# A change to a kernel

A Trainium2 kernel in raw Bass. Each change is traced through the code before it is run; then its result is given, and at the end why.

## The inputs

From the reference program:

~~~python
kernel_name = 'mk_cond_resid_d2_seqx_r8_1b612b'
_drawn_inputs = setup_inputs
def setup_inputs(seed: int=0):
    np.random.seed(seed)
    _w = jnp.asarray
    def _rec_inputs():
        import jax
        import jax.numpy as jnp
        _rk = jax.random.key(seed)
        x = -0.000125 + 0.9999 * jax.random.normal(jax.random.fold_in(_rk, 1), (64, 32, 512), jnp.float32)
        _lenS = 32 - jax.random.randint(jax.random.fold_in(_rk, 7), (64,), 0, max(1, 32 // 4) + 1, jnp.int32)
        _lenS2 = 32 - jax.random.randint(jax.random.fold_in(_rk, 8), (64,), 0, max(1, 32 // 4) + 1, jnp.int32)
        condB_codebook = -0.0625 + 0.715345 * jax.random.normal(jax.random.fold_in(_rk, 11), (64,), jnp.float32)
        itok_B_0_15 = jax.random.randint(jax.random.fold_in(_rk, 12), (64,), 0, 16, jnp.int32)
        return (x, condB_codebook, itok_B_0_15)
    x, condB_codebook, itok_B_0_15 = _rec_inputs()
    def _L0_cond_setup():
        import jax, jax.numpy as jnp
        import numpy as np
        GROUP = 128
        LORA_ALPHA = 32.0
        LORA_RANK = 64
        key = jax.random.key(seed)
        k1, k2, k3, k4 = jax.random.split(key, 4)
        O, I = (512, 512)
        x = jax.random.normal(k1, (4, 256, I), dtype=jnp.float32)
        weight = jax.random.normal(k2, (O, I), dtype=jnp.float32) * 0.02
        wg = weight.reshape(O, I // GROUP, GROUP)
        scale_log = jnp.log(jnp.clip(jnp.max(jnp.abs(wg), axis=2, keepdims=True), 1e-05))
        codebook = jnp.array([-1.0, -0.25, 0.0, 1.0], dtype=jnp.float32)
        lora_A = jax.random.normal(k3, (LORA_RANK, I), dtype=jnp.float32) * 0.02
        lora_B = jax.random.normal(k4, (O, LORA_RANK), dtype=jnp.float32) * 0.02
        return {'x': x, 'weight': weight, 'scale_log': scale_log, 'codebook': codebook, 'lora_A': lora_A, 'lora_B': lora_B}
    _L0_cond_all = _L0_cond_setup()
    _L0_cond_in = {k: v for k, v in _L0_cond_all.items() if k in ('weight', 'scale_log', 'lora_A', 'lora_B')}
    del _L0_cond_all
    def _L1_cond_setup():
        import jax, jax.numpy as jnp
        import numpy as np
        B, C, T = (64, 32, 512)
        S, D = (16, 32)
        key = jax.random.key(seed)
        k1, k2, k3 = jax.random.split(key, 3)
        x = jax.random.normal(k1, (B, C, T), dtype=jnp.float32)
        condition = jax.random.randint(k2, (B,), 0, S, dtype=jnp.int64)
        bound = float(np.sqrt(6.0 / C))
        weights = jax.random.uniform(k3, (S, C, D), dtype=jnp.float32, minval=-bound, maxval=bound)
        return {'x': x, 'condition': condition, 'weights': weights}
    _L1_cond_all = _L1_cond_setup()
    _L1_cond_in = {k: v for k, v in _L1_cond_all.items() if k in ('weights',)}
    del _L1_cond_all
    return {'x': x, 'condB_codebook': condB_codebook, 'itok_B_0_15': itok_B_0_15, 'L0_cond_weight': _L0_cond_in['weight'], 'L0_cond_scale_log': _L0_cond_in['scale_log'], 'L0_cond_lora_A': _L0_cond_in['lora_A'], 'L0_cond_lora_B': _L0_cond_in['lora_B'], 'L1_cond_weights': _L1_cond_in['weights']}
def setup_inputs(seed=0):
    import zlib
    import numpy as np
    out = dict(_drawn_inputs(seed))
    spreads = {}
    factors = {}
    for name, (base, spread) in spreads.items():
        noise = np.random.default_rng([zlib.crc32(name.encode()), seed]).standard_normal(out[name].shape)
        drawn = base * np.exp(spread * noise) if base else spread * noise
        out[name] = jnp.asarray(drawn.astype(out[name].dtype))
    for name, factor in factors.items():
        out[name] = (out[name] * factor).astype(out[name].dtype)
    return out
~~~

## The kernel

This version passes the check below.

~~~python
from contextlib import ExitStack
import concourse.bass as bass
from concourse import mybir
ALU = mybir.AluOpType
ACT = mybir.ActivationFunctionType
F32 = mybir.dt.float32
F32R = mybir.dt.float32r
I32 = mybir.dt.int32
AX_X = mybir.AxisListType.X
P = 128
BIG = 1.5e38
SLOTS = 8
LORA_SCALE = 32.0 / 64.0
LOG2E = 1.4426950408889634
LN2_HI = 0.693359375
LN2_LO = -2.12194440e-4
ROUND = 1.5 * 2.0 ** 23 + 127.0
EXP_COEFFS = [1 / 5040.0, 1 / 720.0, 1 / 120.0, 1 / 24.0, 1 / 6.0, 0.5, 1.0]
def build(nc, x, codebook, tokens, weight, scale_log, lora_a, lora_b, experts, out):
    B, C, T = x.shape
    O, I = weight.shape
    R = lora_a.shape[0]
    L = codebook.shape[0]
    G = scale_log.shape[1]
    NE = experts.shape[0]
    PB = P // C
    RT = B * C // P
    OC = O // P
    IC = I // P
    HALVES = 2
    HO = O // HALVES
    UH = OC // HALVES
    NB_OUT = 3
    STORES = ((4, 4, 4, 4), (4, 4, 4, 2, 1, 1))
    LT = 2
    SHARED_SLOT = SLOTS - 1
    POOL_ADD_AT = (9,11,13)
    POOL_SLOTS = (4, 3)
    PE_UNITS = 1
    KEEP_WARM = (8,0)
    WARM_UP = 10
    Z_FIRST = (15,0,1)
    EARLY = sum(Z_FIRST)
    LATE_HIGH = 11
    TURN_AT = (12,13)
    assert G == IC and T == I and L == 64
    x_rows = x.rearrange("b c t -> (b c) t").rearrange("(r p) t -> p r t", p=P)
    out_rows = out.rearrange("b c t -> (b c) t").rearrange("(r p) t -> p r t", p=P)
    picked_dram = nc.dram_tensor("picked_dram", (B, C * C), F32, kind="Internal").ap()
    with ExitStack() as ctx:
        def sb(name, shape, dt=F32):
            return ctx.enter_context(nc.sbuf_tensor(name, shape, dt))
        def bank(name, shape):
            return ctx.enter_context(nc.psum_tensor(name, shape, F32))
        def sem(name):
            return ctx.enter_context(nc.semaphore(name))
        x_sb = sb("x_sb", [P, RT, T])
        w_sb = sb("w_sb", [P, OC, I])
        la_sb = sb("la_sb", [R, I])
        lb_sb = sb("lb_sb", [P, OC, R])
        slog = sb("slog", [P, OC, G])
        cb_raw = sb("cb_raw", [P, L])
        tok_sb = sb("tok_sb", [B, 1], I32)
        picked = sb("picked", [B, C * C])
        blocks = sb("blocks", [P, RT, P])
        ident = sb("ident", [P, P])
        cb = sb("cb", [P, L])
        half_cb = sb("half_cb", [P, L])
        cbmax = sb("cbmax", [P, 2])
        tree = sb("tree", [P, L + 1])
        used = sb("used", [P, L])
        unused = sb("unused", [P, L])
        level = sb("level", [P, L])
        held = sb("held", [P, L + 1])
        step = sb("step", [P, L])
        step_up = sb("step_up", [P, L])
        key = sb("key", [P, L])
        match = sb("match", [P, SLOTS, L])
        junk = sb("junk", [P, L])
        top = sb("top", [P, SLOTS])
        top_step = sb("top_step", [P, SLOTS])
        base = sb("base", [P, 1])
        count = sb("count", [P, 1])
        count_i = sb("count_i", [P, 1], I32)
        warm_sb = sb("warm_sb", [P, 1])
        NSC = OC * G
        e_x = sb("e_x", [P, NSC])
        e_t = sb("e_t", [P, NSC])
        e_k = sb("e_k", [P, NSC])
        e_r = sb("e_r", [P, NSC])
        e_2k = sb("e_2k", [P, NSC])
        e_p = sb("e_p", [P, 2, NSC])
        scale = sb("scale", [P, OC, G])
        rscale = sb("rscale", [P, OC, G])
        scale_diag = sb("scale_diag", [P, PE_UNITS, G, P])
        lora_sb = sb("lora_sb", [P, I])
        HI = UH * I
        lbt = sb("lbt", [R, O])
        norm = sb("norm", [P, HI])
        jump = sb("jump", [P, SLOTS, HI])
        acc = sb("acc", [P, HI])
        diff = acc
        quant = w_sb
        m_hi = sb("m_hi", [P, IC, O], F32R)
        m_lo = sb("m_lo", [P, IC, O], F32R)
        z_hi = sb("z_hi", [P, RT, IC, P], F32R)
        z_lo = sb("z_lo", [P, RT, IC, P], F32R)
        z_sb = x_sb
        out_sb = x_sb
        delta_ps = bank("delta_ps", [P, UH, I])
        turn_ps = bank("turn_ps", [P, IC, P])
        z_ps = [bank(f"z_ps{i}", [P, IC, P]) for i in range(2)]
        out_ps = bank("out_ps", [P, NB_OUT, 512])
        out_bank = [out_ps[:, k].rearrange("p (i n) -> p i n", i=IC) for k in range(NB_OUT)]
        turn_bank = [turn_ps[:], out_bank[2], turn_ps[:], z_ps[0][:]]
        early_z = [z_ps[0][:], z_ps[1][:], out_bank[0], out_bank[1]]
        def pool_adds(h, s):
            return h * POOL_SLOTS[0] + s - 1
        def z_bank_no(r):
            return r % (4 if r < EARLY else 2)
        lora_in = sem("lora_in")
        slog_in = sem("slog_in")
        cb_in = sem("cb_in")
        tok_in = sem("tok_in")
        w_in = [sem(f"w_in{u}") for u in range(OC)]
        XD = RT // LT
        x_in = [sem(f"x_in{i}") for i in range(XD)]
        picked_in = sem("picked_in")
        gather_started = sem("gather_started")
        blocks_clear = sem("blocks_clear")
        picked_ready = sem("picked_ready")
        pool_step = sem("pool_step")
        ident_ready = sem("ident_ready")
        blocks_ready = sem("blocks_ready")
        lbt_turned = sem("lbt_turned")
        lbt_ready = sem("lbt_ready")
        delta_ready = sem("delta_ready")
        delta_used = sem("delta_used")
        lora_saved = sem("lora_saved")
        picked_out = sem("picked_out")
        scale_ready = sem("scale_ready")
        scale_diag_ready = sem("scale_diag_ready")
        top_matched = sem("top_matched")
        top_step_picked = sem("top_step_picked")
        jump_ready = sem("jump_ready")
        pool_sum_ready = sem("pool_sum_ready")
        quant_ready = sem("quant_ready")
        warm = sem("warm")
        z_copied = sem("z_copied")
        turned = sem("turned")
        m_hi_ready = sem("m_hi_ready")
        m_lo_ready = sem("m_lo_ready")
        z_ready = sem("z_ready")
        z_hi_ready = sem("z_hi_ready")
        z_lo_ready = sem("z_lo_ready")
        out_ready = sem("out_ready")
        out_copied = sem("out_copied")
        stored = sem("stored")
        dve_step = sem("dve_step")
        search_step = sem("search_step")
        block = ctx.enter_context(nc.Block())
        @block.sync
        def _(sp):
            sp.dma_start(tok_sb[:], tokens.rearrange("(b o) -> b o", o=1)).then_inc(tok_in, 16)
            sp.dma_start(slog[:], scale_log.rearrange("(u p) g one -> p u (g one)", p=P)).then_inc(slog_in, 16)
            sp.dma_start(lb_sb[:], lora_b.rearrange("(u p) r -> p u r", p=P)).then_inc(lora_in, 16)
            sp.dma_start(la_sb[:], lora_a).then_inc(lora_in, 16)
            def load_w(u):
                sp.dma_start(w_sb[:, u], weight[u * P:(u + 1) * P]).then_inc(w_in[u], 16)
            def load_x(i):
                rows = slice(i * LT, (i + 1) * LT)
                sp.dma_start(x_sb[:, rows], x_rows[:, rows]).then_inc(x_in[i], 16)
            sp.wait_ge(gather_started, 1)
            load_w(0)
            load_w(1)
            sp.wait_ge(picked_ready, 1)
            sp.dma_start(picked_dram, picked[:]).then_inc(picked_out, 16)
            load_x(0)
            sp.wait_ge(picked_out, 16)
            sp.wait_ge(blocks_clear, 1)
            for q in range(PB):
                sp.dma_start(blocks[q * C:(q + 1) * C, :, q * C:(q + 1) * C],
                             picked_dram.rearrange("(r q) (c d) -> q c r d", q=PB, c=C)[q]
                             ).then_inc(blocks_ready, 16)
            for i in range(1, XD):
                load_x(i)
                if i == XD // 2:
                    load_w(2)
                    load_w(3)
            sent = 0
            for h in range(HALVES):
                r = 0
                for k in STORES[h]:
                    sent += 1
                    sp.wait_ge(out_copied, h * RT + r + k)
                    sp.dma_start(out_rows[:, r:r + k, h * HO:(h + 1) * HO],
                                 out_sb[:, r:r + k, h * HO:(h + 1) * HO]).then_inc(stored, 16)
                    r += k
            sp.wait_ge(stored, 16 * sent)
        @block.gpsimd
        def _(pool):
            nc.gpsimd.memset(ident[:], 0.0).then_inc(pool_step, 1)
            pool.wait_ge(pool_step, 1)
            nc.gpsimd.affine_select(out=ident[:], in_=ident[:], compare_op=ALU.not_equal, fill=1.0, base=0,
                                    pattern=[[-1, P]], channel_multiplier=1).then_inc(ident_ready, 1)
            pool.wait_ge(tok_in, 16)
            nc.gpsimd.indirect_dma_start(picked[:], None, experts.rearrange("e c d -> e (c d)"),
                                         bass.IndirectOffsetOnAxis(ap=tok_sb[:, 0:1], axis=0),
                                         engine_sem=gather_started).then_inc(picked_in, 16)
            nc.gpsimd.memset(blocks[:], 0.0).then_inc(blocks_clear, 1)
            pool.wait_ge(picked_in, 16)
            diagonal = picked[:, 0:C * C:C + 1]
            nc.gpsimd.tensor_scalar(diagonal, diagonal, 1.0, None, ALU.add).then_inc(picked_ready, 1)
            pool.wait_ge(top_matched, 1)
            nc.gpsimd.tensor_tensor(match[:], match[:],
                                    step_up[:].rearrange("p (o l) -> p o l", o=1).broadcast_to([P, SLOTS, L]),
                                    ALU.mult).then_inc(top_step_picked, 1)
            def add_step(h, s):
                pool.wait_ge(jump_ready, h * (POOL_SLOTS[0] + 1) + s + 1)
                if s > 1:
                    pool.wait_ge(pool_sum_ready, pool_adds(h, s))
                place, cols = (s, slice(0, HI)) if s < POOL_SLOTS[h] else (SHARED_SLOT, slice(I, HI))
                nc.gpsimd.tensor_tensor(jump[:, 0, cols], jump[:, 0, cols], jump[:, place, cols], ALU.add
                                        ).then_inc(pool_sum_ready, 1)
            for s in range(1, POOL_SLOTS[0] + 1):
                add_step(0, s)
            for r in range(RT):
                pool.wait_ge(z_copied, r + 1)
                if r >= LATE_HIGH:
                    pool.wait_ge(z_hi_ready, r + 1)
                flat = z_hi[:, r].rearrange("p i n -> p (i n)")
                nc.gpsimd.tensor_tensor(z_lo[:, r].rearrange("p i n -> p (i n)"), z_sb[:, r],
                                        flat.bitcast(F32), ALU.subtract).then_inc(z_lo_ready, 1)
                if r in POOL_ADD_AT:
                    add_step(1, POOL_ADD_AT.index(r) + 1)
        @block.scalar
        def _(act):
            act.dma_start(cb_raw[:], codebook.rearrange("(o l) -> o l", o=1).broadcast_to([P, L])
                          ).then_inc(cb_in, 16)
            act.wait_ge(ident_ready, 1)
            nc.scalar.activation(warm_sb[:], ident[:, 0:1], ACT.Copy).then_inc(warm, 1)
            act.wait_ge(lbt_turned, 1)
            nc.scalar.activation(lbt[:], turn_ps[0:R].rearrange("p a b -> p (a b)"), ACT.Copy,
                                 scale=LORA_SCALE).then_inc(lbt_ready, 1)
            act.wait_ge(scale_ready, 1)
            for u in range(PE_UNITS):
                for g in range(G):
                    nc.scalar.activation(scale_diag[:, u, g], ident[:], ACT.Copy,
                                         scale=scale[:, u, g:g + 1]).then_inc(scale_diag_ready, 1)
            act.wait_ge(delta_ready, UH)
            act.wait_ge(delta_used, 1)
            nc.scalar.activation(lora_sb[:], delta_ps[:, 1], ACT.Copy).then_inc(lora_saved, 1)
            def high_z(r):
                act.wait_ge(z_ready, r + 1)
                bank = early_z[z_bank_no(r)]
                if r < LATE_HIGH:
                    nc.scalar.activation(z_hi[:, r], bank, ACT.Copy).then_inc(z_hi_ready, 1)
                nc.scalar.activation(z_sb[:, r], bank.rearrange("p i n -> p (i n)"), ACT.Copy
                                     ).then_inc(z_copied, 1)
            def late_high(r):
                act.wait_ge(z_copied, r + 1)
                nc.scalar.activation(z_hi[:, r].rearrange("p i n -> p (i n)"), z_sb[:, r], ACT.Copy
                                     ).then_inc(z_hi_ready, 1)
            def high_m(u):
                act.wait_ge(turned, u + 1)
                nc.scalar.activation(m_hi[:, :, u * P:(u + 1) * P], turn_bank[u], ACT.Copy).then_inc(m_hi_ready, 1)
            def copy_out(n):
                h, r = n // RT, n % RT
                act.wait_ge(out_ready, n + 1)
                nc.scalar.activation(out_sb[:, r, h * HO:(h + 1) * HO], out_ps[:, n % NB_OUT, 0:HO],
                                     ACT.Copy).then_inc(out_copied, 1)
            for u in range(UH):
                for r in range(sum(Z_FIRST[:u]), sum(Z_FIRST[:u + 1])):
                    high_z(r)
                high_m(u)
            for r in range(sum(Z_FIRST[:UH]), EARLY):
                high_z(r)
            for r in range(RT):
                if r + EARLY < RT:
                    high_z(r + EARLY)
                copy_out(r)
                if r + LATE_HIGH < RT:
                    late_high(r + LATE_HIGH)
                if r == TURN_AT[0]:
                    high_m(2)
                if r == TURN_AT[1]:
                    high_m(3)
            for n in range(RT, 2 * RT):
                copy_out(n)
        @block.tensor
        def _(pe):
            pe.wait_ge(ident_ready, 1)
            for _ in range(WARM_UP):
                nc.tensor.matmul(delta_ps[:, 0, 0:P], ident[:], ident[:], start=True, stop=True)
            pe.wait_ge(lora_in, 32)
            for u in range(OC):
                last = nc.tensor.transpose(turn_ps[0:R, u, :], lb_sb[:, u, :], ident[:])
            last.then_inc(lbt_turned, 1)
            def delta(u):
                if u == 0:
                    pe.wait_ge(lbt_ready, 1)
                if u == UH:
                    pe.wait_ge(delta_used, 1)
                if u == UH + 1:
                    pe.wait_ge(lora_saved, 1)
                nc.tensor.matmul(delta_ps[:, u % UH], lbt[:, u * P:(u + 1) * P], la_sb[:], start=True,
                                 stop=True).then_inc(delta_ready, 1)
            def make_z(r):
                pe.wait_ge(x_in[r // (RT // XD)], 16)
                if r == 0:
                    pe.wait_ge(blocks_ready, 16 * PB)
                before = [t for t in range(r) if z_bank_no(t) == z_bank_no(r)]
                if before:
                    pe.wait_ge(z_copied, before[-1] + 1)
                for i in range(IC):
                    last = nc.tensor.matmul(early_z[z_bank_no(r)][:, i, :], x_sb[:, r, i * P:(i + 1) * P], blocks[:, r, :],
                                            start=True, stop=True)
                last.then_inc(z_ready, 1)
            def turn(u):
                pe.wait_ge(quant_ready, u + 1)
                if u == 0:
                    pe.wait_ge(scale_diag_ready, PE_UNITS * G)
                if u == 2:
                    pe.wait_ge(m_lo_ready, 1)
                if u == 3:
                    pe.wait_ge(z_copied, RT)
                own = slice(u * P, (u + 1) * P)
                for i in range(IC):
                    chunk = slice(i * P, (i + 1) * P)
                    if u >= PE_UNITS:
                        last = nc.tensor.transpose(turn_bank[u][:, i, :], quant[:, u, chunk], ident[:])
                        continue
                    nc.tensor.matmul(turn_bank[u][:, i, :], quant[:, u, chunk], scale_diag[:, u, i], start=True, stop=False)
                    if i == u:
                        nc.tensor.matmul(turn_bank[u][:, i, :], ident[:], ident[:], start=False, stop=False)
                    last = nc.tensor.matmul(turn_bank[u][:, i, :], la_sb[:, chunk], lbt[:, own], start=False, stop=True)
                last.then_inc(turned, 1)
            def product(n):
                h, r = n // RT, n % RT
                if r == 0:
                    pe.wait_ge(m_hi_ready, (h + 1) * UH)
                    pe.wait_ge(m_lo_ready, (h + 1) * UH)
                if h == 0:
                    pe.wait_ge(z_hi_ready, r + 1)
                    pe.wait_ge(z_lo_ready, r + 1)
                    before = [t for t in range(EARLY) if z_bank_no(t) == 2 + n]
                    if before:
                        pe.wait_ge(z_copied, before[-1] + 1)
                if n >= NB_OUT:
                    pe.wait_ge(out_copied, n - NB_OUT + 1)
                dst = out_ps[:, n % NB_OUT, 0:HO]
                cols = slice(h * HO, (h + 1) * HO)
                k = 0
                for i in range(IC):
                    for zz, mm in ((z_lo, m_hi), (z_hi, m_lo), (z_hi, m_hi)):
                        last = nc.tensor.matmul(dst, zz[:, r, i, :], mm[:, i, cols], start=(k == 0),
                                                stop=(k == 3 * IC - 1))
                        k += 1
                last.then_inc(out_ready, 1)
            delta(0)
            delta(1)
            for _ in range(KEEP_WARM[0]):
                nc.tensor.matmul(out_ps[:, 2, 0:P], ident[:], ident[:], start=True, stop=True)
            delta(2)
            delta(3)
            for _ in range(KEEP_WARM[1]):
                nc.tensor.matmul(out_ps[:, 2, 0:P], ident[:], ident[:], start=True, stop=True)
            make_z(0)
            for r in range(1, Z_FIRST[0]):
                make_z(r)
            turn(0)
            for r in range(Z_FIRST[0], sum(Z_FIRST[:2])):
                make_z(r)
            turn(1)
            for r in range(sum(Z_FIRST[:UH]), EARLY):
                make_z(r)
            for r in range(RT):
                if r + EARLY < RT:
                    make_z(r + EARLY)
                product(r)
                if r == TURN_AT[0]:
                    turn(2)
                if r == TURN_AT[1]:
                    turn(3)
            for n in range(RT, 2 * RT):
                product(n)
        @block.vector
        def _(dve):
            done = [0]
            def run(ins):
                done[0] += 1
                ins.then_inc(dve_step, 1)
                return done[0]
            def need(n):
                dve.wait_ge(dve_step, n)
            V = nc.vector
            dve.wait_ge(slog_in, 16)
            s_in = slog[:].rearrange("p u g -> p (u g)")
            a = run(V.tensor_scalar(e_x[:], s_in, -87.0, 88.0, ALU.max, ALU.min))
            dve.wait_ge(cb_in, 16)
            b = run(V.tensor_reduce(cbmax[:, 0:1], cb_raw[:], AX_X, ALU.max, apply_absolute_value=True))
            need(a)
            a = run(V.tensor_scalar(e_t[:], e_x[:], LOG2E, ROUND, ALU.mult, ALU.add))
            need(b)
            b = run(V.tensor_scalar(cbmax[:, 1:2], cbmax[:, 0:1], 1e-8, None, ALU.max))
            need(a)
            a = run(V.tensor_scalar(e_k[:], e_t[:], ROUND, None, ALU.subtract))
            need(b)
            b = run(V.reciprocal(cbmax[:, 0:1], cbmax[:, 1:2]))
            need(a)
            a = run(V.scalar_tensor_tensor(e_r[:], e_k[:], -LN2_HI, e_x[:], ALU.mult, ALU.add))
            need(b)
            b = run(V.tensor_scalar(cb[:], cb_raw[:], cbmax[:, 0:1], None, ALU.mult))
            need(a)
            a = run(V.scalar_tensor_tensor(e_r[:], e_k[:], -LN2_LO, e_r[:], ALU.mult, ALU.add))
            need(b)
            b = run(V.tensor_scalar(half_cb[:], cb[:], 0.5, None, ALU.mult))
            run(V.tensor_scalar(e_2k[:].bitcast(I32), e_t[:].bitcast(I32), 23, None, ALU.logical_shift_left))
            run(V.memset(tree[:, 0:1], -BIG))
            run(V.memset(tree[:, L:L + 1], BIG))
            run(V.memset(held[:, 0:1], 0.0))
            need(b)
            b = run(V.tensor_tensor(tree[:, 1:L], half_cb[:, 0:L - 1], half_cb[:, 1:L], ALU.add))
            need(a)
            a = run(V.tensor_scalar(e_p[:, 0], e_r[:], EXP_COEFFS[0], None, ALU.mult))
            n_exp = 1
            s = L // 4
            while s >= 1:
                nodes, low, high = tree[:, s:L:2 * s], tree[:, 0:L:2 * s], tree[:, 2 * s:L + 1:2 * s]
                need(b)
                b = run(V.tensor_tensor(nodes, nodes, low, ALU.max))
                need(a)
                a = run(V.scalar_tensor_tensor(e_p[:, n_exp % 2], e_p[:, (n_exp - 1) % 2], EXP_COEFFS[n_exp],
                                               e_r[:], ALU.add, ALU.mult))
                n_exp += 1
                need(b)
                b = run(V.tensor_tensor(nodes, nodes, high, ALU.min))
                s //= 2
            while n_exp < len(EXP_COEFFS):
                need(a)
                a = run(V.scalar_tensor_tensor(e_p[:, n_exp % 2], e_p[:, (n_exp - 1) % 2], EXP_COEFFS[n_exp],
                                               e_r[:], ALU.add, ALU.mult))
                n_exp += 1
            need(b)
            b = run(V.tensor_tensor(used[:], tree[:, 0:L], tree[:, 1:L + 1], ALU.is_lt))
            need(a)
            scale_flat = scale[:].rearrange("p u g -> p (u g)")
            a = run(V.scalar_tensor_tensor(scale_flat, e_p[:, (n_exp - 1) % 2], 1.0, e_2k[:], ALU.add, ALU.mult))
            need(b)
            b = run(V.tensor_scalar(unused[:], used[:], -1.0, 1.0, ALU.mult, ALU.add))
            b2 = run(V.tensor_tensor(level[:], used[:], cb[:], ALU.mult))
            k1 = run(V.tensor_scalar(key[:], used[:], 2 * BIG, -BIG, ALU.mult, ALU.add))
            need(a)
            a = run(V.reciprocal(rscale[:].rearrange("p u g -> p (u g)"), scale_flat))
            dve.sem_inc(scale_ready, 1)
            need(b2)
            b = run(V.tensor_tensor_scan(held[:, 1:L + 1], unused[:], level[:], 0.0, ALU.mult, ALU.add))
            need(k1)
            k1 = run(V.tensor_tensor(key[:], key[:], tree[:, 0:L], ALU.min))
            need(b)
            b = run(V.tensor_tensor(step[:], held[:, 1:L + 1], held[:, 0:L], ALU.subtract))
            need(k1)
            k1 = run(V.max(top[:], key[:]))
            need(b)
            b = run(V.scalar_tensor_tensor(step_up[:], tree[:, 0:L], -BIG, step[:], ALU.is_gt, ALU.mult))
            run(V.scalar_tensor_tensor(junk[:], tree[:, 0:L], -BIG, step[:], ALU.is_equal, ALU.mult,
                                       accum_out=base[:]))
            c = run(V.tensor_reduce(count[:], used[:], AX_X, ALU.add))
            delta_flat = delta_ps[:].rearrange("p u i -> p (u i)")
            used_levels = []
            def half_of_w(h):
                return w_sb[:, h * UH:(h + 1) * UH].rearrange("p u i -> p (u i)")
            def by_scale(flat):
                return flat.rearrange("p (k i) -> p k i", i=I // G)
            def of_groups(scales, h):
                one = scales[:, h * UH:(h + 1) * UH].rearrange("p u (g o) -> p (u g) o", o=1)
                return one.broadcast_to([P, UH * G, I // G])
            def add_lora(h):
                for u in range(h * UH, (h + 1) * UH):
                    dve.wait_ge(w_in[u], 16)
                dve.wait_ge(delta_ready, (h + 1) * UH)
                return run(V.tensor_tensor(half_of_w(h), half_of_w(h), delta_flat, ALU.add))
            def normalize(h, lora_added):
                need(lora_added)
                if h == 0:
                    dve.sem_inc(delta_used, 1)
                return run(V.tensor_tensor(by_scale(norm[:]), by_scale(half_of_w(h)), of_groups(rscale, h),
                                           ALU.mult))
            def quantize(h, normalized):
                need(normalized)
                def step_over(s):
                    return V.tensor_scalar(jump[:, s], norm[:], top[:, s:s + 1], top_step[:, s:s + 1],
                                           ALU.is_gt, ALU.mult)
                for s in range(POOL_SLOTS[h]):
                    step_over(s).then_inc(jump_ready, 1)
                mine = range(POOL_SLOTS[h], SLOTS)
                j = {s: run(step_over(s)) for s in mine[0:3]}
                need(j[mine[1]])
                a = run(V.scalar_tensor_tensor(acc[:], jump[:, mine[0]], base[:, 0:1], jump[:, mine[1]],
                                               ALU.add, ALU.add))
                for s in mine[2:]:
                    if s + 1 in mine:
                        j[s + 1] = run(step_over(s + 1))
                    need(max(j[s], a))
                    cols = slice(0, HI)
                    if s == SHARED_SLOT:
                        dve.sem_inc(jump_ready, 1)
                        cols = slice(0, I)
                    a = run(V.tensor_tensor(acc[:, cols], acc[:, cols], jump[:, s, cols], ALU.add))
                if h == 0:
                    need(levels_counted)
                    used_levels.append(dve.value_load(count_i[0:1, 0:1], min_val=1, max_val=L))
                with dve.If(used_levels[0] > SLOTS + 1):
                    need(a)
                    dve.wait_ge(pool_sum_ready, pool_adds(h, POOL_SLOTS[h] + 1))
                    first = h * (2 * L + 2)
                    V.memset(acc[:], 0.0).then_inc(search_step, 1)
                    with dve.Fori(0, L) as k:
                        V.tensor_scalar(jump[:, 1], norm[:], tree[:, bass.ds(k, 1)], step[:, bass.ds(k, 1)],
                                        ALU.is_gt, ALU.mult).then_inc(search_step, 1)
                        dve.wait_ge(search_step, k * 2 + (first + 2))
                        V.tensor_tensor(acc[:], acc[:], jump[:, 1], ALU.add).then_inc(search_step, 1)
                        dve.wait_ge(search_step, k * 2 + (first + 3))
                    V.memset(jump[:, 0], 0.0).then_inc(search_step, 1)
                    dve.wait_ge(search_step, first + 2 * L + 2)
                need(a)
                for v in range(UH):
                    u = h * UH + v
                    cols = slice(v * I, (v + 1) * I)
                    dve.wait_ge(pool_sum_ready, pool_adds(h, POOL_SLOTS[h] + v))
                    n = run(V.tensor_tensor(acc[:, cols], acc[:, cols], jump[:, 0, cols], ALU.add))
                    need(n)
                    n = run(V.tensor_tensor(diff[:, cols], acc[:, cols], norm[:, cols], ALU.subtract))
                    need(n)
                    if u < PE_UNITS:
                        V.tensor_tensor(quant[:, u], diff[:, cols], norm[:, cols], ALU.add).then_inc(quant_ready, 1)
                        continue
                    n = run(V.tensor_tensor(acc[:, cols], diff[:, cols], norm[:, cols], ALU.add))
                    need(n)
                    lora = lora_sb[:] if u == 1 else delta_ps[:, v]
                    if u == 1:
                        dve.wait_ge(lora_saved, 1)
                    for g in range(G):
                        group = slice(g * P, (g + 1) * P)
                        n = run(V.scalar_tensor_tensor(quant[:, u, group], acc[:, v * I + g * P:v * I + (g + 1) * P],
                                                       scale[:, u, g:g + 1], lora[:, group],
                                                       ALU.mult, ALU.add))
                    need(n)
                    own = quant[:, u, u * P:(u + 1) * P]
                    V.tensor_tensor(own, own, ident[:], ALU.add).then_inc(quant_ready, 1)
            def low_m(u):
                dve.wait_ge(m_hi_ready, u + 1)
                cols = slice(u * P, (u + 1) * P)
                V.tensor_tensor(m_lo[:, :, cols], turn_bank[u], m_hi[:, :, cols].bitcast(F32),
                                ALU.subtract).then_inc(m_lo_ready, 1)
            need(c)
            levels_counted = run(V.tensor_copy(count_i[:], count[:]))
            need(max(k1, b))
            V.tensor_tensor(match[:], top[:].rearrange("p (s o) -> p s o", o=1).broadcast_to([P, SLOTS, L]),
                            key[:].rearrange("p (o l) -> p o l", o=1).broadcast_to([P, SLOTS, L]),
                            ALU.is_equal).then_inc(top_matched, 1)
            lora_added = add_lora(0)
            normalized = normalize(0, lora_added)
            dve.wait_ge(top_step_picked, 1)
            slots_known = run(V.tensor_reduce(top_step[:], match[:], AX_X, ALU.add))
            need(slots_known)
            quantize(0, normalized)
            low_m(0)
            low_m(1)
            quantize(1, normalize(1, add_lora(1)))
            low_m(2)
            low_m(3)
INPUTS = ["x", "condB_codebook", "itok_B_0_15", "L0_cond_weight", "L0_cond_scale_log", "L0_cond_lora_A",
          "L0_cond_lora_B", "L1_cond_weights"]
def kernel(**inputs):
    import numpy as np
    import concourse.bacc as bacc
    from concourse.bass_utils import run_bass_kernel_spmd
    nc = bacc.Bacc("TRN2", target_bir_lowering=False, num_devices=1)
    arrays, args = {}, []
    for name in INPUTS:
        a = np.ascontiguousarray(inputs[name])
        arrays[f"in_{name}"] = a
        args.append(nc.dram_tensor(f"in_{name}", a.shape, mybir.dt.from_np(a.dtype), kind="ExternalInput").ap())
    shape = inputs["x"].shape
    args.append(nc.dram_tensor("out_0", shape, F32, kind="ExternalOutput").ap())
    build(nc, *args)
    r = run_bass_kernel_spmd(nc, [arrays], core_ids=[0])
    return r.results[0]["out_0"]
~~~

## The check

Each version is built for the chip and then run in the instruction-level simulator with its race detector on. The run must end, and the outputs must be finite and agree with the reference within bounds. A version can fail by a data race, a semaphore race, a deadlock, NaN or inf, wrong values, a read of memory that it has not written, or a refusal by the build. The simulator fills memory that was never written with NaN and refuses most reads of bytes that still belong to an earlier tile.

## Change 1, to the kernel above

~~~diff
--- before.py
+++ after.py
@@ -39,10 +39,11 @@
     PE_UNITS = 1
     KEEP_WARM = (8,0)
     WARM_UP = 10
-    Z_FIRST = (15,0,1)
+    Z_FIRST = (14,1,1)
     EARLY = sum(Z_FIRST)
+    M_PARTS = (slice(0, 2), slice(2, 4))
     LATE_HIGH = 11
-    TURN_AT = (12,13)
+    TURN_AT = (12,14)
     assert G == IC and T == I and L == 64
     x_rows = x.rearrange("b c t -> (b c) t").rearrange("(r p) t -> p r t", p=P)
     out_rows = out.rearrange("b c t -> (b c) t").rearrange("(r p) t -> p r t", p=P)
@@ -321,7 +322,7 @@
                 if u == 0:
                     pe.wait_ge(scale_diag_ready, PE_UNITS * G)
                 if u == 2:
-                    pe.wait_ge(m_lo_ready, 1)
+                    pe.wait_ge(m_lo_ready, len(M_PARTS))
                 if u == 3:
                     pe.wait_ge(z_copied, RT)
                 own = slice(u * P, (u + 1) * P)
@@ -337,9 +338,6 @@
                 last.then_inc(turned, 1)
             def product(n):
                 h, r = n // RT, n % RT
-                if r == 0:
-                    pe.wait_ge(m_hi_ready, (h + 1) * UH)
-                    pe.wait_ge(m_lo_ready, (h + 1) * UH)
                 if h == 0:
                     pe.wait_ge(z_hi_ready, r + 1)
                     pe.wait_ge(z_lo_ready, r + 1)
@@ -352,6 +350,9 @@
                 cols = slice(h * HO, (h + 1) * HO)
                 k = 0
                 for i in range(IC):
+                    for k_part, part in enumerate(M_PARTS):
+                        if r == 0 and i == part.start:
+                            pe.wait_ge(m_lo_ready, ((h + 1) * UH - 1) * len(M_PARTS) + k_part + 1)
                     for zz, mm in ((z_lo, m_hi), (z_hi, m_lo), (z_hi, m_hi)):
                         last = nc.tensor.matmul(dst, zz[:, r, i, :], mm[:, i, cols], start=(k == 0),
                                                 stop=(k == 3 * IC - 1))
@@ -551,8 +552,9 @@
             def low_m(u):
                 dve.wait_ge(m_hi_ready, u + 1)
                 cols = slice(u * P, (u + 1) * P)
-                V.tensor_tensor(m_lo[:, :, cols], turn_bank[u], m_hi[:, :, cols].bitcast(F32),
-                                ALU.subtract).then_inc(m_lo_ready, 1)
+                for part in M_PARTS:
+                    V.tensor_tensor(m_lo[:, part, cols], turn_bank[u][:, part], m_hi[:, part, cols].bitcast(F32),
+                                    ALU.subtract).then_inc(m_lo_ready, 1)
             need(c)
             levels_counted = run(V.tensor_copy(count_i[:], count[:]))
             need(max(k1, b))
~~~

### Trace

1. The diff, in order.
 - `Z_FIRST` goes from (15,0,1) to (14,1,1). This regroups `make_z` and `high_z` around turns 0 and 1.
 - `M_PARTS` is new, two slices over the IC axis of `m_lo`.
 - `TURN_AT` goes to (12,14). It moves `turn(3)` and `high_m(3)`.
 - The `turn(2)` wait on `m_lo_ready` goes from 1 to 2.
 - `product` loses its r == 0 waits on `m_hi_ready` and `m_lo_ready`.
 - `product` gains a `m_lo_ready` wait inside the i loop.
 - `low_m` issues two subtractions, each with an increment.

2. Sizes. RT = 64·32/128 = 16, OC = IC = 4, UH = 2, HO = 256. EARLY is 14+1+1 = 16, as before, so `z_bank_no(r)` stays r % 4 for every r, and `r + EARLY < RT` is never true. TensorE's order is z0..z13, turn(0), z14, turn(1), z15, then the products. ScalarE's loops give high_z 0..13, high_m(0), high_z(14), high_m(1), high_z(15). The two orders match, so `z_ready` and `turned` are consumed in the order produced.

3. Could z14 hit a bank still in use? Its bank number is 2, which is `out_bank[0]`. Its earlier users are r = 2, 6, 10, so it waits `z_copied` ≥ 11. z15 uses `out_bank[1]` and waits for 12. ScalarE reaches both values within its first group, before `high_m(0)`. turn(0) writes `turn_ps`, whose earlier reader, the `lbt` copy, ended before `lbt_ready`, awaited in `delta(0)`. turn(1) writes `out_bank[2]`, which no z uses; the KEEP_WARM matmuls there are TensorE's own and complete in program order. The banks are distinct, so the regrouping disturbs none.

4. Does the new early order form a cycle? turn(0) needs `quant_ready` 1. VectorE reaches it through the pool adds of half 0, which Pool issues before its z loop, and through deltas issued before any z. turn(1) needs `quant_ready` 2, which needs `lora_saved` at most; ScalarE issues that before `high_z(0)`. z14 waits only for copies made before `high_m(0)`. No edge runs backwards.

5. Counts of `m_lo_ready`. low_m(0) gives 1, 2; low_m(1) gives 3, 4; low_m(2) gives 5, 6; low_m(3) gives 7, 8. All increments come from VectorE, whose queue the Trainium skill's PSUM page describes as strict FIFO. For product(0) the new expression is (2−1)·2 + 0 + 1 = 3 at i = 0 and 4 at i = 2. For product(16) it is (4−1)·2 + 1 = 7 at i = 0 and 8 at i = 2. No wait asks for more than 8.

6. Are the bytes behind a wait of 3 complete? At i = 0 and 1, product(0) reads `m_lo[:, i, 0:256]`. Columns 0:128 come from low_m(0), both parts done at 2. Columns 128:256 for i in 0:2 come from low_m(1) part 0, done at 3. At i = 2 and 3 part 1 is needed, done at 4. Products 1 to 15 follow in TensorE's order and inherit 4. For product(16), columns 256:384 are done at 6, columns 384:512 part 0 at 7 and part 1 at 8. The coverage is exact.

7. Who now guards `m_hi` after the removed wait? low_m(u) starts with `dve.wait_ge(m_hi_ready, u + 1)`. A count of 3 can come only from low_m(1), issued behind `m_hi_ready` ≥ 2; `high_m(1)` writes all four chunks in one instruction. A count of 7 lies behind `m_hi_ready` ≥ 4 in the same way. ScalarE's write precedes VectorE's wait, whose subtraction precedes TensorE's wait, so the order is transitive.

8. Does starting product(0) at 3 clash in PSUM while low_m(1) part 1 still reads? That part reads `out_bank[2]`, while product(0) writes `out_ps` bank 0. Bank 0's former contents, z14, are guarded by `before[-1] + 1` = 15 on `z_copied`. product(1) waits for 16. product(2) is the first to overwrite bank 2; it has no `before` entry and n < 3, but product(0)'s i = 2 wait already passed 4, so both parts of low_m(1) and `high_m(1)` are done with it. The wait in the middle of an accumulation group adds no matmul to the bank and leaves its written bits alone.

9. turn(2) overwrites `turn_ps`. Waiting for 2 means both parts of low_m(0) have read it; high_m(0) is behind them. At 1 this wait alone would not have covered the second part, which product(0)'s earlier wait for 4 covers anyway.

10. Could moving turn(3) stall? TensorE issues product(14), turn(3), product(15). ScalarE issues copy_out(14), high_m(3), copy_out(15). product(15) needs `out_copied` 13, and turn(3) needs `quant_ready` 4, which needs `pool_sum_ready` 4+5−1−1 = 7. The h = 1 values are pool_adds(1,3) = 6 and pool_adds(1,4) = 7. Pool makes the seventh at r = 13, behind z_hi 14 from late_high(13) at ScalarE's r = 2, and `jump_ready` 9: five from half 0, three plus the shared one from half 1. VectorE reaches that after low_m(1) without any product. product(14) needs `z_lo_ready` 15, made after that add, so it too is reachable. low_m(2) waits for high_m(2) at r = 12, low_m(3) for high_m(3), and product(16) for `out_copied` 14 and `m_lo_ready` 7. All resolve.

11. Operands of the split `low_m`: output [P, 2, 128] of float32r in SBUF, one PSUM input [P, 2, 128], one SBUF input through a same-size bitcast. One PSUM tensor input is within the skill's VectorE limit, and dim 0 remains the partitions. The two instructions touch disjoint chunks, so their adjacency needs no wait. `turn_bank[u]` is an access pattern for every u, so the extra slice applies.

12. Overwriting of `z_sb` by `copy_out(r)` still follows `z_lo_ready` and `z_hi_ready` through `out_ready`; ScalarE's h = 0 writes of `m_hi` columns 256:512 are disjoint from the columns products 13 to 15 read. The riskiest new access is product(0)'s read of `m_hi` and `m_lo` at count 3, closed by `dve.wait_ge(m_hi_ready, u + 1)` and the i = 2 wait for 4. No fault was found; the forecast is that the version passes.

Verdict before the run: it passes the check (chance of passing: 94 in 100).

### Result

The version passed the check.

## Why change 1 passed

A near version failed with a data race:

~~~text
PsumBankConflict: PSUM bank conflict (core 0): DVE READ(turn_ps) and the earlier Activation READ(turn_ps) both use PSUM bank 2, partitions 0-31, and nothing orders them: the earlier instruction is Activation instruction #35 and engine DVE is only synchronized with Activation instructions through #34.
Prior Instruction I-226 : ACT Activation out=[dt.float32r@m_hi_set+1024:[[2048, 128], [512, 2], [1, 128]]] in=[dt.float32@turn_ps_set+256:[[512, 128], [1, 256]], 0, 1, 0] func=ActivationFunctionType.Copy  update:S[m_hi_ready]++1
[cut]
~~~

From that version to this one:

~~~diff
--- before.py
+++ after.py
@@ -44,5 +44,5 @@
     M_PARTS = (slice(0, 2), slice(2, 4))
     LATE_HIGH = 11
-    TURN_AT = (13,14)
+    TURN_AT = (12,14)
     assert G == IC and T == I and L == 64
     x_rows = x.rearrange("b c t -> (b c) t").rearrange("(r p) t -> p r t", p=P)
@@ -265,7 +265,5 @@
             def high_m(u):
                 act.wait_ge(turned, u + 1)
-                for part in M_PARTS:
-                    nc.scalar.activation(m_hi[:, part, u * P:(u + 1) * P], turn_bank[u][:, part], ACT.Copy
-                                         ).then_inc(m_hi_ready, 1)
+                nc.scalar.activation(m_hi[:, :, u * P:(u + 1) * P], turn_bank[u], ACT.Copy).then_inc(m_hi_ready, 1)
             def copy_out(n):
                 h, r = n // RT, n % RT
@@ -553,7 +551,7 @@
                     V.tensor_tensor(own, own, ident[:], ALU.add).then_inc(quant_ready, 1)
             def low_m(u):
+                dve.wait_ge(m_hi_ready, u + 1)
                 cols = slice(u * P, (u + 1) * P)
-                for k, part in enumerate(M_PARTS):
-                    dve.wait_ge(m_hi_ready, u * len(M_PARTS) + k + 1)
+                for part in M_PARTS:
                     V.tensor_tensor(m_lo[:, part, cols], turn_bank[u][:, part], m_hi[:, part, cols].bitcast(F32),
                                     ALU.subtract).then_inc(m_lo_ready, 1)
~~~

The place most easily broken is `turn_bank[u]`, which both ScalarE and VectorE read. For u = 0 and 2 it is `turn_ps`, one PSUM bank. Here `high_m(u)` reads all four chunks in one activation with one increment, and `low_m(u)` puts `dve.wait_ge(m_hi_ready, u + 1)` ahead of both subtractions, so ScalarE has finished with the bank before VectorE enters.

The near version split the activation by `M_PARTS` and let VectorE wait for `u * len(M_PARTS) + k + 1`. Its first subtraction therefore needed only the first half. The message shows this: ScalarE's read `turn_ps_set+256`, the second half, is instruction #35, while VectorE is synchronized only through #34. The columns differ but the bank does not. The deciding rule is the Trainium skill's PSUM rule: two engines must not access one bank × quadrant together, reads against reads included. The message states the same for bank 2.

Splitting only VectorE's work is safe here, since both parts stand behind the one wait for ScalarE's whole read and touch disjoint chunks. TensorE's finer waits cover the rest: `product(0)` waits for `m_lo_ready` 3, then 4, `product(16)` for 7, then 8, and `turn(2)` for 2, so both reads of `turn_ps` end before it is overwritten.

On a chip. No chip run of this version is shown, and a pass in the simulator leaves that open.

The trace in hindsight. The forecast was right. Step 7 decided it, by quoting `dve.wait_ge(m_hi_ready, u + 1)` and noting that one instruction makes all chunks. It used this for the `m_hi` bytes; the two engines' reads of one bank were not raised there, though the same line closes them.

Step 4, "needs `lora_saved` at most", is false: `quant_ready` 2 also lies behind `pool_sum_ready` 4, from pool_adds(0,5), besides the weight and delta waits. The Pool adds that step names for `quant_ready` 1 supply it, so there is still no cycle. That step's "z14 waits only for copies" also leaves out `pe.wait_ge(x_in[r // (RT // XD)], 16)`: z14 waits for `x_in[7]` too, a load that Sync issues without waiting for any z or turn.

Step 10, "4+5−1−1 = 7", has wrong terms: pool_adds(1,4) is 4+4−1 = 7, as its next sentence says.

The pass agrees with step 10's finding that turn(3) at 14 does not stall, in the simulator.

To carry over. When a PSUM evacuation shared by two engines is split into column parts, check that the second engine's first access waits for the first engine's last access to that bank, even when both only read and the columns differ.
